# SP schedule that stores the B/C rows of each sequence to DRAM in the selective-scan layer

A Trainium2 kernel in raw Bass, reviewed for correctness before it was run.

## The reference

~~~python
import numpy as np
import jax
import jax.numpy as jnp
def _softmax(x, axis=-1):
    return jax.nn.softmax(x, axis=axis)
def _gelu(x):
    return jax.nn.gelu(x, approximate=True)
def _silu(x):
    return jax.nn.silu(x)
def _sigmoid(x):
    return jax.nn.sigmoid(x)
def _layernorm(x, axis=-1, eps=1e-05):
    m = jnp.mean(x, axis=axis, keepdims=True)
    v = jnp.var(x, axis=axis, keepdims=True)
    return (x - m) / jnp.sqrt(v + eps)
def _scatter_add(tgt, idx, src, axis=0):
    return tgt.at[idx].add(src)
def _segment_sum(src, seg, n):
    return jax.ops.segment_sum(src, seg, n)
kernel_name = 'mk_macaron_d2_jaxref_r8_0274de'
def setup_inputs(seed: int=0):
    np.random.seed(seed)
    _w = jnp.asarray
    def _L0_attn_setup():
        import jax, jax.numpy as jnp
        import numpy as np
        import math
        D_MODEL = 128
        HEAD_DIM = 128
        BATCH, SEQ = (4, 512)
        key = jax.random.key(seed)
        ks = jax.random.split(key, 10)
        s_in = 1.0 / math.sqrt(D_MODEL)
        s_out = 1.0 / math.sqrt(HEAD_DIM)
        x = jax.random.normal(ks[0], (BATCH, SEQ, D_MODEL), dtype=jnp.float32)
        wavelengths = jnp.arange(1, HEAD_DIM + 1, dtype=jnp.float32) * 2.0 * math.pi / HEAD_DIM
        phase_bias = jnp.zeros((HEAD_DIM,), dtype=jnp.float32)
        Wq = jax.random.uniform(ks[1], (HEAD_DIM, D_MODEL), jnp.float32, -s_in, s_in)
        bq = jax.random.uniform(ks[2], (HEAD_DIM,), jnp.float32, -s_in, s_in)
        Wk = jax.random.uniform(ks[3], (HEAD_DIM, D_MODEL), jnp.float32, -s_in, s_in)
        bk = jax.random.uniform(ks[4], (HEAD_DIM,), jnp.float32, -s_in, s_in)
        Wv = jax.random.uniform(ks[5], (HEAD_DIM, D_MODEL), jnp.float32, -s_in, s_in)
        bv = jax.random.uniform(ks[6], (HEAD_DIM,), jnp.float32, -s_in, s_in)
        Wo = jax.random.uniform(ks[7], (D_MODEL, HEAD_DIM), jnp.float32, -s_out, s_out)
        bo = jax.random.uniform(ks[8], (D_MODEL,), jnp.float32, -s_out, s_out)
        return {'x': x, 'wavelengths': wavelengths, 'phase_bias': phase_bias, 'Wq': Wq, 'bq': bq, 'Wk': Wk, 'bk': bk, 'Wv': Wv, 'bv': bv, 'Wo': Wo, 'bo': bo}
    _L0_attn_in = _L0_attn_setup()
    def _L0_ffn_setup():
        import jax, jax.numpy as jnp
        import numpy as np
        NUM_EXPERTS = 8
        TOP_K = 2
        N_EMBD = 128
        B, T = (4, 256)
        key = jax.random.key(seed)
        k_x, k_g, k_e = jax.random.split(key, 3)
        x = jax.random.normal(k_x, (B, T, N_EMBD), dtype=jnp.float32)
        scale = 1.0 / np.sqrt(N_EMBD)
        gate_w = jax.random.uniform(k_g, (NUM_EXPERTS, N_EMBD), dtype=jnp.float32, minval=-scale, maxval=scale)
        expert_w = jax.random.uniform(k_e, (NUM_EXPERTS, N_EMBD, N_EMBD), dtype=jnp.float32, minval=-scale, maxval=scale)
        return {'x': x, 'gate_w': gate_w, 'expert_w': expert_w}
    _L0_ffn_in = _L0_ffn_setup()
    def _L1_attn_setup():
        import jax, jax.numpy as jnp
        import numpy as np
        from jax import lax
        D_MODEL, D_INNER, D_STATE, DT_RANK, D_CONV = (128, 256, 16, 64, 4)
        B, L = (2, 128)
        def _depthwise_conv_same(x, k, b):
            kw = k.shape[0]
            y = lax.conv_general_dilated(x, k, window_strides=(1,), padding=[((kw - 1) // 2, kw // 2)], dimension_numbers=('NWC', 'WIO', 'NWC'), feature_group_count=x.shape[-1])
            return y + b
        def _selective_scan(u, delta, A, Bm, Cm, Dv):
            deltaA = jnp.exp(jnp.einsum('bld,dn->bldn', delta, A))
            deltaB_u = (delta * u)[..., None] * Bm[:, :, None, :]
            dA = jnp.transpose(deltaA, (1, 0, 2, 3))
            dBu = jnp.transpose(deltaB_u, (1, 0, 2, 3))
            Ct = jnp.transpose(Cm, (1, 0, 2))
            h0 = jnp.zeros((u.shape[0], u.shape[2], A.shape[1]), u.dtype)
            def step(h, t):
                dA_t, dBu_t, C_t = t
                h = dA_t * h + dBu_t
                return (h, jnp.einsum('bdn,bn->bd', h, C_t))
            _, ys = lax.scan(step, h0, (dA, dBu, Ct))
            y = jnp.transpose(ys, (1, 0, 2))
            return y + u * Dv
        key = jax.random.key(seed)
        ks = jax.random.split(key, 8)
        f32 = jnp.float32
        return {'inputs': jax.random.normal(ks[0], (B, L, D_MODEL), f32), 'W_in': jax.random.normal(ks[1], (D_MODEL, 2 * D_INNER), f32) / np.sqrt(D_MODEL), 'K_conv': jax.random.normal(ks[2], (D_CONV, 1, D_INNER), f32) / np.sqrt(D_CONV), 'b_conv': jnp.zeros((D_INNER,), f32), 'W_x': jax.random.normal(ks[3], (D_MODEL, DT_RANK + 2 * D_STATE), f32) / np.sqrt(D_MODEL), 'W_dt': jax.random.normal(ks[4], (DT_RANK, D_INNER), f32) / np.sqrt(DT_RANK), 'b_dt': jnp.zeros((D_INNER,), f32), 'A_log': 0.02 * jax.random.normal(ks[5], (D_INNER, D_STATE), f32), 'D': jnp.ones((D_INNER,), f32), 'W_out': jax.random.normal(ks[6], (D_INNER, D_MODEL), f32) / np.sqrt(D_INNER), 'b_out': jnp.zeros((D_MODEL,), f32)}
    _L1_attn_in = _L1_attn_setup()
    def _L1_ffn_setup():
        import jax, jax.numpy as jnp
        import numpy as np
        HIDDEN = 128
        HEAD_DIM = 64
        N_EXPERTS = 16
        MIN_EXPERTS = 2
        B, T = (4, 256)
        def _normalize(x, axis):
            n = jnp.sqrt(jnp.sum(x * x, axis=axis, keepdims=True))
            return x / jnp.maximum(n, 1e-12)
        def _ste(x):
            hard = jax.lax.stop_gradient((x > 0).astype(x.dtype))
            return hard + x - jax.lax.stop_gradient(x)
        def _gating(hidden_states, sim_matrix, gates):
            b, t, c = hidden_states.shape
            flat = hidden_states.reshape(b * t, c)
            logits = _normalize(flat, -1) @ _normalize(sim_matrix, 0) - jax.nn.sigmoid(gates)
            gated = jax.nn.relu(logits)
            mask = _ste(gated)
            inactive = jnp.sum(mask, axis=1) == 0
            _, fb_idx = jax.lax.top_k(logits, MIN_EXPERTS)
            fb = jnp.zeros_like(mask).at[jnp.arange(b * t)[:, None], fb_idx].set(1.0)
            fb_applied = inactive[:, None] & (fb > 0)
            mask = jnp.where(fb_applied, 1.0, mask)
            masked_logits = jnp.where(mask > 0, gated, -jnp.inf)
            return jax.nn.softmax(masked_logits, axis=-1).reshape(b, t, -1)
        key = jax.random.key(seed)
        ks = jax.random.split(key, 6)
        xav_qkv = float(np.sqrt(6.0 / (HIDDEN + HEAD_DIM)))
        return {'hidden_states': jax.random.normal(ks[0], (B, T, HIDDEN), dtype=jnp.float32), 'sim_matrix': jax.random.normal(ks[1], (HIDDEN, N_EXPERTS), dtype=jnp.float32), 'gates': jnp.zeros((N_EXPERTS,), dtype=jnp.float32), 'q_proj': jax.random.uniform(ks[2], (N_EXPERTS, HIDDEN, HEAD_DIM), jnp.float32, -xav_qkv, xav_qkv), 'k_proj': jax.random.uniform(ks[3], (N_EXPERTS, HIDDEN, HEAD_DIM), jnp.float32, -xav_qkv, xav_qkv), 'v_proj': jax.random.uniform(ks[4], (N_EXPERTS, HIDDEN, HEAD_DIM), jnp.float32, -xav_qkv, xav_qkv), 'o_proj': jax.random.uniform(ks[5], (N_EXPERTS, HEAD_DIM, HIDDEN), jnp.float32, -xav_qkv, xav_qkv)}
    _L1_ffn_in = _L1_ffn_setup()
    _d = {'L0_attn_x': _L0_attn_in['x'], 'L0_attn_wavelengths': _L0_attn_in['wavelengths'], 'L0_attn_phase_bias': _L0_attn_in['phase_bias'], 'L0_attn_Wq': _L0_attn_in['Wq'], 'L0_attn_bq': _L0_attn_in['bq'], 'L0_attn_Wk': _L0_attn_in['Wk'], 'L0_attn_bk': _L0_attn_in['bk'], 'L0_attn_Wv': _L0_attn_in['Wv'], 'L0_attn_bv': _L0_attn_in['bv'], 'L0_attn_Wo': _L0_attn_in['Wo'], 'L0_attn_bo': _L0_attn_in['bo'], 'L0_ffn_gate_w': _L0_ffn_in['gate_w'], 'L0_ffn_expert_w': _L0_ffn_in['expert_w'], 'L1_attn_W_in': _L1_attn_in['W_in'], 'L1_attn_K_conv': _L1_attn_in['K_conv'], 'L1_attn_b_conv': _L1_attn_in['b_conv'], 'L1_attn_W_x': _L1_attn_in['W_x'], 'L1_attn_W_dt': _L1_attn_in['W_dt'], 'L1_attn_b_dt': _L1_attn_in['b_dt'], 'L1_attn_A_log': _L1_attn_in['A_log'], 'L1_attn_D': _L1_attn_in['D'], 'L1_attn_W_out': _L1_attn_in['W_out'], 'L1_attn_b_out': _L1_attn_in['b_out'], 'L1_ffn_sim_matrix': _L1_ffn_in['sim_matrix'], 'L1_ffn_gates': _L1_ffn_in['gates'], 'L1_ffn_q_proj': _L1_ffn_in['q_proj'], 'L1_ffn_k_proj': _L1_ffn_in['k_proj'], 'L1_ffn_v_proj': _L1_ffn_in['v_proj'], 'L1_ffn_o_proj': _L1_ffn_in['o_proj']}
    _x0 = _d['L0_attn_x']
    _d['L0_attn_x'] = jax.random.normal(jax.random.fold_in(jax.random.key(seed), 1), (8, 512, 128), dtype=_x0.dtype)
    del _x0
    return _d
def reference(L0_attn_x, L0_attn_wavelengths, L0_attn_phase_bias, L0_attn_Wq, L0_attn_bq, L0_attn_Wk, L0_attn_bk, L0_attn_Wv, L0_attn_bv, L0_attn_Wo, L0_attn_bo, L0_ffn_gate_w, L0_ffn_expert_w, L1_attn_W_in, L1_attn_K_conv, L1_attn_b_conv, L1_attn_W_x, L1_attn_W_dt, L1_attn_b_dt, L1_attn_A_log, L1_attn_D, L1_attn_W_out, L1_attn_b_out, L1_ffn_sim_matrix, L1_ffn_gates, L1_ffn_q_proj, L1_ffn_k_proj, L1_ffn_v_proj, L1_ffn_o_proj):
    def _L0_attn_ref(x, wavelengths, phase_bias, Wq, bq, Wk, bk, Wv, bv, Wo, bo):
        import jax, jax.numpy as jnp
        import numpy as np
        import math
        D_MODEL = 128
        HEAD_DIM = 128
        BATCH, SEQ = (4, 512)
        Q = jnp.einsum('bsd,hd->bsh', x, Wq) + bq
        K = jnp.einsum('bsd,hd->bsh', x, Wk) + bk
        V = jnp.einsum('bsd,hd->bsh', x, Wv) + bv
        inv_w = 1.0 / (wavelengths + 1e-08)
        theta_q = Q * inv_w + phase_bias
        theta_k = K * inv_w + phase_bias
        sim = jnp.einsum('bqh,bkh->bqk', jnp.cos(theta_q), jnp.cos(theta_k)) + jnp.einsum('bqh,bkh->bqk', jnp.sin(theta_q), jnp.sin(theta_k))
        weights = jax.nn.softmax(sim / math.sqrt(HEAD_DIM), axis=-1)
        out = jnp.einsum('bqk,bkh->bqh', weights, V)
        return jnp.einsum('bqh,dh->bqd', out, Wo) + bo
    def _L0_ffn_ref(x, gate_w, expert_w):
        import jax, jax.numpy as jnp
        import numpy as np
        NUM_EXPERTS = 8
        TOP_K = 2
        N_EMBD = 128
        B, T = (4, 256)
        Bb, Tt, C = x.shape
        xf = x.reshape(Bb * Tt, C)
        logits = xf @ gate_w.T
        w, sel = jax.lax.top_k(logits, TOP_K)
        w = jax.nn.softmax(w.astype(jnp.float32), axis=1).astype(xf.dtype)
        n = xf.shape[0]
        w_full = jnp.zeros((n, NUM_EXPERTS), dtype=xf.dtype)
        w_full = w_full.at[jnp.arange(n)[:, None], sel].add(w)
        expert_out = jnp.einsum('nc,edc->ned', xf, expert_w)
        out = jnp.einsum('ne,ned->nd', w_full, expert_out)
        return out.reshape(Bb, Tt, C)
    def _L1_attn_ref(inputs, W_in, K_conv, b_conv, W_x, W_dt, b_dt, A_log, D, W_out, b_out):
        import jax, jax.numpy as jnp
        import numpy as np
        from jax import lax
        D_MODEL, D_INNER, D_STATE, DT_RANK, D_CONV = (128, 256, 16, 64, 4)
        B, L = (2, 128)
        def _depthwise_conv_same(x, k, b):
            kw = k.shape[0]
            y = lax.conv_general_dilated(x, k, window_strides=(1,), padding=[((kw - 1) // 2, kw // 2)], dimension_numbers=('NWC', 'WIO', 'NWC'), feature_group_count=x.shape[-1])
            return y + b
        def _selective_scan(u, delta, A, Bm, Cm, Dv):
            deltaA = jnp.exp(jnp.einsum('bld,dn->bldn', delta, A))
            deltaB_u = (delta * u)[..., None] * Bm[:, :, None, :]
            dA = jnp.transpose(deltaA, (1, 0, 2, 3))
            dBu = jnp.transpose(deltaB_u, (1, 0, 2, 3))
            Ct = jnp.transpose(Cm, (1, 0, 2))
            h0 = jnp.zeros((u.shape[0], u.shape[2], A.shape[1]), u.dtype)
            def step(h, t):
                dA_t, dBu_t, C_t = t
                h = dA_t * h + dBu_t
                return (h, jnp.einsum('bdn,bn->bd', h, C_t))
            _, ys = lax.scan(step, h0, (dA, dBu, Ct))
            y = jnp.transpose(ys, (1, 0, 2))
            return y + u * Dv
        x_and_res = inputs @ W_in
        x, res = jnp.split(x_and_res, 2, axis=-1)
        x = jax.nn.silu(_depthwise_conv_same(x, K_conv, b_conv))
        A = -jnp.exp(A_log)
        x_dbl = inputs @ W_x
        delta, Bm, Cm = jnp.split(x_dbl, [DT_RANK, DT_RANK + D_STATE], axis=-1)
        delta = jax.nn.softplus(delta @ W_dt + b_dt)
        y = _selective_scan(x, delta, A, Bm, Cm, D)
        y = y * jax.nn.silu(res)
        return y @ W_out + b_out
    def _L1_ffn_ref(hidden_states, sim_matrix, gates, q_proj, k_proj, v_proj, o_proj):
        import jax, jax.numpy as jnp
        import numpy as np
        HIDDEN = 128
        HEAD_DIM = 64
        N_EXPERTS = 16
        MIN_EXPERTS = 2
        B, T = (4, 256)
        def _normalize(x, axis):
            n = jnp.sqrt(jnp.sum(x * x, axis=axis, keepdims=True))
            return x / jnp.maximum(n, 1e-12)
        def _ste(x):
            hard = jax.lax.stop_gradient((x > 0).astype(x.dtype))
            return hard + x - jax.lax.stop_gradient(x)
        def _gating(hidden_states, sim_matrix, gates):
            b, t, c = hidden_states.shape
            flat = hidden_states.reshape(b * t, c)
            logits = _normalize(flat, -1) @ _normalize(sim_matrix, 0) - jax.nn.sigmoid(gates)
            gated = jax.nn.relu(logits)
            mask = _ste(gated)
            inactive = jnp.sum(mask, axis=1) == 0
            _, fb_idx = jax.lax.top_k(logits, MIN_EXPERTS)
            fb = jnp.zeros_like(mask).at[jnp.arange(b * t)[:, None], fb_idx].set(1.0)
            fb_applied = inactive[:, None] & (fb > 0)
            mask = jnp.where(fb_applied, 1.0, mask)
            masked_logits = jnp.where(mask > 0, gated, -jnp.inf)
            return jax.nn.softmax(masked_logits, axis=-1).reshape(b, t, -1)
        b, t, c = hidden_states.shape
        rw = _gating(hidden_states, sim_matrix, gates)
        q = jnp.einsum('bte,bted->btd', rw, jnp.einsum('btc,ecd->bted', hidden_states, q_proj))
        k = jnp.einsum('bte,bted->btd', rw, jnp.einsum('btc,ecd->bted', hidden_states, k_proj))
        v = jnp.einsum('bte,bted->btd', rw, jnp.einsum('btc,ecd->bted', hidden_states, v_proj))
        scale = 1.0 / jnp.sqrt(jnp.asarray(HEAD_DIM, dtype=q.dtype))
        scores = jnp.einsum('bqd,bkd->bqk', q, k) * scale
        causal = jnp.tril(jnp.ones((t, t), dtype=bool))
        scores = jnp.where(causal, scores, -jnp.inf)
        attn = jnp.einsum('bqk,bkd->bqd', jax.nn.softmax(scores, axis=-1), v)
        mixed = attn[:, :, None, :] * rw[..., None]
        return jnp.einsum('bted,edc->btc', mixed, o_proj)
    x = L0_attn_x
    x = x + 0.5 * _L0_ffn_ref(_layernorm(x, axis=-1), L0_ffn_gate_w, L0_ffn_expert_w)
    x = x + _L0_attn_ref(_layernorm(x, axis=-1), L0_attn_wavelengths, L0_attn_phase_bias, L0_attn_Wq, L0_attn_bq, L0_attn_Wk, L0_attn_bk, L0_attn_Wv, L0_attn_bv, L0_attn_Wo, L0_attn_bo)
    x = x + 0.5 * _L0_ffn_ref(_layernorm(x, axis=-1), L0_ffn_gate_w, L0_ffn_expert_w)
    x = x + 0.5 * _L1_ffn_ref(_layernorm(x, axis=-1), L1_ffn_sim_matrix, L1_ffn_gates, L1_ffn_q_proj, L1_ffn_k_proj, L1_ffn_v_proj, L1_ffn_o_proj)
    x = x + _L1_attn_ref(_layernorm(x, axis=-1), L1_attn_W_in, L1_attn_K_conv, L1_attn_b_conv, L1_attn_W_x, L1_attn_W_dt, L1_attn_b_dt, L1_attn_A_log, L1_attn_D, L1_attn_W_out, L1_attn_b_out)
    x = x + 0.5 * _L1_ffn_ref(_layernorm(x, axis=-1), L1_ffn_sim_matrix, L1_ffn_gates, L1_ffn_q_proj, L1_ffn_k_proj, L1_ffn_v_proj, L1_ffn_o_proj)
    return x
_drawn_inputs = setup_inputs
def setup_inputs(seed=0):
    import zlib
    import numpy as np
    out = dict(_drawn_inputs(seed))
    spreads = {'L0_attn_phase_bias': (0.0, 0.1),
     'L1_attn_b_conv': (0.0, 0.1),
     'L1_attn_b_dt': (0.0, 0.1),
     'L1_attn_D': (1.0, 0.2),
     'L1_attn_b_out': (0.0, 0.1),
     'L1_ffn_gates': (0.0, 0.1)}
    factors = {}
    for name, (base, spread) in spreads.items():
        noise = np.random.default_rng([zlib.crc32(name.encode()), seed]).standard_normal(out[name].shape)
        drawn = base * np.exp(spread * noise) if base else spread * noise
        out[name] = jnp.asarray(drawn.astype(out[name].dtype))
    for name, factor in factors.items():
        out[name] = (out[name] * factor).astype(out[name].dtype)
    return out
~~~

## The kernel before

This version failed with a data race:

~~~text
RaceCondition: Single-core race (core 0)
WRITE(bc_dram) without proper synchronization with prior op WRITE(bc_dram) that updates bc_out to 16, but this WRITE only waited on bc_out >= 0. Both are SDMA packets (numbered per (queue, engine) ring, over the whole run, in the order their producers registered them): prior is packets on HWDGE queue of SP (qSPDynamicHW) engines 0,1,2,3,4,5,6,7,8,9,10,11,12,13,14,15 (#314 on engine 0); current is packets on HWDGE queue of SP (qSPDynamicHW) engines 0,1,2,3,4,5,6,7,8,9,10,11,12,13,14,15 (#315 on engine 0): same ring (engine 0), but no packet from #314 up to (not including) #315 carries DMB or WB [cut]
Prior Instruction I-713 :  SP DMACopy wait:S[dlt_sb]>=66 out=[dt.float32@bc_dram_set:[[512, 32], [1, 512]]] in=[dt.float32@xnT0_set:[[512, 32], [1, 512]]] queue=qSPDynamicHW mode=Copy oob_is_err=True cce_op=AluOpType.bypass single_packet=False ant_dge_precooked=True  update:S[bc_out]+=16
Current Instruction I-715 :  SP DMACopy wait:S[dlt_sb]>=66 out=[dt.float32@bc_dram_set:[[512, 32], [1, 512]]] in=[dt.float32@xnT0_set:[[512, 32], [1, 512]]] queue=qSPDynamicHW mode=Copy oob_is_err=True cce_op=AluOpType.bypass single_packet=False ant_dge_precooked=True  update:S[bc_out]+=16
~~~

Parts that the change does not touch are left out, as marked.

~~~python
from contextlib import ExitStack
import math
import numpy as np
import concourse.bass as bass
from concourse import mybir
F32 = mybir.dt.float32
BF16 = mybir.dt.bfloat16
ALU = mybir.AluOpType
ACT = mybir.ActivationFunctionType
AX = mybir.AxisListType.X
P = 128
NB = 8
L = 512
NT = L // P
E1 = 8
E2 = 16
HD = 64
NS = 16
DI = 256
NH = DI // P
DR = 64
W3 = 96
EPS = 1e-5
TINY = 1e-24
LOW = -3.0e38
ROUND = 1.5 * 2.0 ** 23
TURN = float(np.nextafter(np.float32(2 * math.pi), np.float32(0)))
HEAD = 64
LEAD = 3
RING = 4
def seen(count):
    return count + HEAD
PAIRS = E2 // 2
UNIT = E2 + PAIRS
AHEAD = 2
# ... lines 36 to 47 left out
CLOCK = range(-UNIT, UNIT * (NB + 1) + 16)
SLOTS = 8
GSLOTS = 16
LOOK = 5
# ... lines 52 to 60 left out
GROUP = 4
GT = GROUP * NT
FFN = NB * E1
HALF = GROUP * E1
FFN_CLOCK = range(-HALF, FFN + 4)
# ... lines 66 to 71 left out
UNITS = NH * NS
ALL = NB * UNITS
ON_POOL = (2, 5, 8, 11, 14)
HRING = 8
DRING = 6
# ... lines 77 to 79 left out
FRONT_IN = {"xT": 7, "dlt": 7, "conv0": 2, "conv1": 2, "z0": 2, "z1": 7, "res0": 2, "res1": 7, "out": 7}
FIRST_IN = {7: 1, 2: 4}
SCAN_CLOCK = range(-UNITS - 16, ALL + 12)
def on_pool(k):
    return k % UNITS // NH in ON_POOL
def products(k, pool):
    return sum(on_pool(i) == pool for i in range(k))
# ... lines 87 to 90 left out
def sum_at(k):
    return max(k + (6 if on_pool(k) else 3), k // UNITS * UNITS + 7)
SUM_ORDER = sorted(range(ALL), key=lambda k: (sum_at(k), k))
SUM_RANK = {k: i + 1 for i, k in enumerate(SUM_ORDER)}
TURNS = sorted([(UNITS * (b - 1) + at, name, b) for b in range(NB) for name, at in (SECOND7 if b == 1 else FRONT7).items()]
               + [(UNITS * (b + 1) + OUT7, "out", b) for b in range(NB)])
BEFORE7 = {}
for i in (2, 7):
# ... lines 99 to 101 left out
def sums_of(b, h):
    return max(SUM_RANK[b * UNITS + NH * s + h] for s in range(NS))
def on_clock(front, front_at, second_at, back=None, back_at=()):
    return ([(back(b), UNITS * (b + 1), back_at) for b in range(NB)] if back else []) + [
        (front(b), UNITS * (b - 1), second_at if b == 1 else front_at) for b in range(1, NB)]
def step(steps, slot, at):
    if slot in at:
# ... lines 109 to 123 left out
def macaron(nc, x, wl, phase, WqT, bq, WkT, bk, Wv, bv, WoT, bo, gateT, expT, W_in, K_conv, b_conv, W_x,
            W_dt, b_dt, A_log, D, W_out, b_out, sim, gates, wqkv, wo2, out):
    with ExitStack() as ctx:
        def sb(name, shape, dt=F32):
            return ctx.enter_context(nc.sbuf_tensor(name, shape, dt))
        progress = []
        def sem(name):
            s = ctx.enter_context(nc.semaphore(name))
            progress.append(s)
            return s
        def plain(name):
            return ctx.enter_context(nc.semaphore(name))
# ... lines 136 to 172 left out
        A = sb("A", [P, NH, NS])
        stats = sb("stats", [P, NT * 6])
        mv = sb("mv", [P, NT, 2])
        ve = sb("ve", [P, NT])
        rstd = sb("rstd", [P, NT])
        nsq = sb("nsq", [P, NT])
        invn = sb("invn", [P, NT])
        xn = sb("xn", [P, NT, P])
        xnT = [sb(f"xnT{i}", [P, L]) for i in range(2)]
        lg, eq, pos, oh1, oh2, wts, rem = (sb(n, [P, NT, E2]) for n in ("lg", "eq", "pos", "oh1", "oh2", "wts", "rem"))
        m1, m2, p1, den, anyon = (sb(n, [P, NT]) for n in ("m1", "m2", "p1", "den", "anyon"))
        ex = sb("ex", [P, NT, E2])
        w3 = sb("w3", [P, NT, W3], BF16)
        wT3 = [sb(f"wT3{i}", [W3, L], BF16) for i in range(3)]
        rev8 = sb("rev8", [P, GT, E1])
        gstats = sb("gstats", [P, GT * 6])
        gmv = sb("gmv", [P, GT, 2])
        gve, grstd, gnmr, gm1, gm2, gp1, gden, gex = (sb(n, [P, GT]) for n in ("gve", "grstd", "gnmr", "gm1", "gm2", "gp1", "gden", "gex"))
        glg, geq, gpos, goh1, goh2, gwts, grem = (sb(n, [P, GT, E1]) for n in ("glg", "geq", "gpos", "goh1", "goh2", "gwts", "grem"))
        grows = sb("grows", [P, P])
        xe = [sb(f"xe{i}", [P, L]) for i in range(RING)]
        both = sb("both", [P, 16, L])
        trn = [both[:, i, :] for i in range(2)]
        whole = [both[:, 2 + i, :] for i in range(2)]
        frac = both[:, 4:8, :]
        feat = both[:, 8:12, :]
        PT = both[:, 12:16, :]
        gxT = [both[:, b, :] for b in range(NB)]
        vext = sb("vext", [P, NT, P + 2])
        rden = sb("rden", [P, NT])
        qk_sb = sb("qk_sb", [P, NT, P])
        v2 = sb("v2", [P, NT, 2, HD])
        qT = sb("qT", [HD, L])
        kT = sb("kT", [HD, L])
        smax = sb("smax", [P, NT])
        nmax = sb("nmax", [P, NT])
        dens = sb("dens", [P, NT])
        prob = [sb(f"prob{i}", [P, L]) for i in range(2)]
        prT = [sb(f"prT{i}", [P, L]) for i in range(2)]
        at2 = sb("at2", [P, L])
        xpad = sb("xpad", [P, L + 4])
        rstd_s, nmr_s = (sb(n, [P, NB, NT]) for n in ("rstd_s", "nmr_s"))
        th = sb("th", [P, L])
        thr = sb("thr", [P, L])
        u2 = [sb(f"u2{i}", [P, NH, L]) for i in range(2)]
        g2 = [sb(f"g2{i}", [P, NH, L]) for i in range(2)]
        dlt = sb("dlt", [DR + 1, L])
        az = sb("az", [P, L])
        ez = sb("ez", [P, L])
        lz = sb("lz", [P, L])
        dt_ = [sb(f"dt{i}", [P, NH, L]) for i in range(2)]
        du = [sb(f"du{i}", [P, NH, L]) for i in range(2)]
        less = sb("less", [64, 32], BF16)
        Bs = prob + prT
        dB = [both[:, i, :] for i in range(DRING)]
        hc = [both[:, DRING + i, :] for i in range(HRING)]
        yg = both[:, DRING + HRING:16, :]
        wide = [t[:, h, :] for t in dt_ + du for h in range(NH)]
        w_rows = nc.dram_tensor("w_rows", [2 * NB, E2, L], F32).ap()
        rows_sb = [t[0:E2, :] for t in (th, thr)]
        gwide = [t[:, h, :] for t in dt_ + du + g2 + u2 for h in range(NH)]
        g_dram = nc.dram_tensor("g_dram", [2 * NB, E1, L], F32).ap()
        bc_dram = nc.dram_tensor("bc_dram", [NB, 2 * NS, L], F32).ap()
        bc_rows = xnT[0][0:2 * NS, :]
        hs = [sb(f"hs{i}", [P, L]) for i in range(HRING - RING)] + xe
        bcT3 = wT3
        Cs = [at2[:], qk_sb[:].rearrange("p j c -> p (j c)")]
        xn_odd = prob[0][:].rearrange("p (j c) -> p j c", j=NT)
        bias_rest, bias_part, bias_own = (t[0:3, 0:P + DI] for t in (az, ez, lz))
        taps = both[:, 8:10, :]
        tap_rows = [hs[0], hs[1]]
        bank = [ctx.enter_context(nc.psum_tensor(f"bank{i}", [P, L], F32)) for i in range(8)]
        decay = [bank[0], bank[6]]
        def front_bank(name, b):
            return bank[FRONT_IN[name] if b else FIRST_IN[FRONT_IN[name]]]
        C_bank = [bank[3], bank[1]]
        x_in = [plain(f"x_in{i}") for i in range(2)]
        w_ffn = plain("w_ffn")
        w_in = plain("w_in")
        set_pool, set_dve, set_pe, set_act = (plain(n) for n in ("set_pool", "set_dve", "set_pe", "set_act"))
        chain_dve = plain("chain_dve")
        chain_pool = plain("chain_pool")
        layer_done = plain("layer_done")
        stored = plain("stored")
        rows_out = plain("rows_out")
        g_out = plain("g_out")
        gwide_in = [plain(f"gwide_in{i}") for i in range(GSLOTS)]
        gT_ps, gT_sb = sem("gT_ps"), sem("gT_sb")
        bc_out = plain("bc_out")
        B_in = [plain(f"B_in{i}") for i in range(RING)]
        C_in = [plain(f"C_in{i}") for i in range(2)]
        rows_ps, rows_made = sem("rows_ps"), sem("rows_made")
        wide_in = [plain(f"wide_in{i}") for i in range(SLOTS)]
        gvar_made, grstd_made, gnmr_made, gex_in, gex_out, gw3_made = (
            sem(n) for n in ("gvar_made", "grstd_made", "gnmr_made", "gex_in", "gex_out", "gw3_made"))
        ln_var = sem("ln_var")
        ln_rstd = sem("ln_rstd")
        sc_var, sc_rstd = sem("sc_var"), sem("sc_rstd")
        xn_made = sem("xn_made")
        xT_ps = sem("xT_ps")
        xT_sb = sem("xT_sb")
        nsq_made = sem("nsq_made")
        invn_made = sem("invn_made")
        lg_ps = sem("lg_ps")
        w3_made = sem("w3_made")
        wT_ps = sem("wT_ps")
        wT_sb = sem("wT_sb")
        bc_ps = sem("bc_ps")
        xe_made = sem("xe_made")
        xe_used = sem("xe_used")
        acc_ps = sem("acc_ps")
        acc_used = sem("acc_used")
        ex_in = sem("ex_in")
        ex_out = sem("ex_out")
        qk_ps, turn_used, frac_made, feat_made, v_ps, v_made, s_ps, p_made = (
            sem(n) for n in ("qk_ps", "turn_used", "frac_made", "feat_made", "v_ps", "v_made", "s_ps", "p_made"))
        qkv_sb, qkT_ps, qkT_sb, sc_ps, nmax_made, prob_made, pT_ps, pT_sb, at_ps, at_sb = (
            sem(n) for n in ("qkv_sb", "qkT_ps", "qkT_sb", "sc_ps", "nmax_made", "prob_made", "pT_ps", "pT_sb", "at_ps", "at_sb"))
        nmr_made, bank7_ps, part_ps, dlt_sb, g_made, th_made, thr_made, u_made, Du_done, ez_made, ln_made, dt_made, gates_made, \
            bcT_sb, C_ps, dA_made, dB_made, h_made, hc_dve, hc_pool, hc_used, yg_made = (
                sem(n) for n in ("nmr_made", "bank7_ps", "part_ps", "dlt_sb", "g_made", "th_made", "thr_made", "u_made", "Du_done", "ez_made",
                                 "ln_made", "dt_made", "gates_made", "bcT_sb", "C_ps",
                                 "dA_made", "dB_made", "h_made", "hc_dve", "hc_pool", "hc_used", "yg_made"))
        loads = [
            (wq_sb[:], WqT), (wk_sb[:], WkT), (wv_sb[:], Wv), (wo_sb[:], WoT),
            (cols[:, 0:1], wl.unsqueeze(1)), (cols[:, 1:2], phase.unsqueeze(1)), (cols[:, 2:3], bq.unsqueeze(1)),
            (cols[:, 3:4], bk.unsqueeze(1)), (cols[:, 4:5], bv.unsqueeze(1)),
            (bo_row[:], bo.unsqueeze(0).to_broadcast([P, P])),
            (bias_rows[:, 0:P], b_out.unsqueeze(0).to_broadcast([3, P])),
            (bias_rows[:, P:P + DI], b_conv.unsqueeze(0).to_broadcast([3, DI])),
            (sig[:], gates.unsqueeze(0).to_broadcast([P, E2])),
            (sim_sb[:], sim), (wqkv_sb[:], wqkv), (wo2_sb[:], wo2),
            (win_sb[:], W_in), (wx_sb[:], W_x), (wdt_sb[0:DR, :], W_dt), (wdt_sb[DR:DR + 1, :], b_dt.unsqueeze(0)),
            (wout_sb[:], W_out.rearrange("(h p) c -> p h c", p=P)),
            (kc[:], K_conv),
            (D_sb[:], D.rearrange("(h p) -> p h", p=P)), (A[:], A_log.rearrange("(h p) n -> p h n", p=P)),
        ]
        ffn_loads = [(gate_sb[:], gateT), (exp_sb[:], expT)]
        LOADED = 16 * len(loads)
        xr = x.rearrange("b (j p) c -> b p j c", p=P)
        outr = out.rearrange("b (j p) c -> b p j c", p=P)
        def tile(b, j):
            return xs[:, bass.ds(b * L + j * P, P)]
        def seq(b):
            return xs[:, bass.ds(b * L, L)]
        def layer_end(eng, layer):
            eng.drain().then_inc(layer_done, 1)
            eng.wait_ge(layer_done, 4 * (layer + 1))
        block = ctx.enter_context(nc.Block())
        @block.sync
        def _(sp):
            def load_x(b):
                sp.dma_start(xs[:, b * L:(b + 1) * L].rearrange("p (j c) -> p j c", j=NT), xr[b]).then_inc(x_in[b // GROUP], 16)
            for b in range(GROUP):
                load_x(b)
            for dst, src in ffn_loads:
                sp.dma_start(dst, src).then_inc(w_ffn, 16)
            for s in progress:
                sp.sem_inc(s, HEAD)
            for b in range(GROUP, NB):
                load_x(b)
            with nc.allow_non_contiguous_dma(reason="small vectors, one element to a partition"):
                for dst, src in loads:
                    sp.dma_start(dst, src).then_inc(w_in, 16)
            def store(b):
                sp.wait_ge(acc_used, seen(5 * NB + b + 1))
                sp.dma_start(outr[b], xs[:, b * L:(b + 1) * L].rearrange("p (j c) -> p j c", j=NT)).then_inc(stored, 16)
            def rows_to_dram(r, b):
                sp.wait_ge(rows_made, seen(r * NB + b + 1))
                sp.dma_start(w_rows[r * NB + b], rows_sb[b % 2]).then_inc(rows_out, 16)
            def widen(r, m):
                n = r * NB * E2 + m
                c, e = divmod(m, E2)
                if e == 0:
                    sp.wait_ge(rows_out, 16 * (r * NB + c + 1))
                if n >= SLOTS:
                    sp.wait_ge(xe_made, seen(expert_before(r, m)))
                else:
                    sp.wait_ge(xe_made, seen(2 * FFN - GSLOTS + n + 1))
                sp.dma_start(wide[n % SLOTS], w_rows[r * NB + c, e:e + 1, :].to_broadcast([P, L])).then_inc(wide_in[n % SLOTS], 16)
            def bc_to_dram(b):
                sp.wait_ge(dlt_sb, seen(2 * (b + 1)))
                sp.dma_start(bc_dram[b], bc_rows).then_inc(bc_out, 16)
            def widen_B(s):
                b, e = divmod(s, NS)
                if e == 0:
                    sp.wait_ge(bc_out, 16 * (b + 1))
                if s == 0:
                    sp.wait_ge(at_ps, seen(NT * NB))
                if s >= RING:
                    sp.wait_ge(dB_made, seen(NH * (s + 1 - RING)))
                sp.dma_start(Bs[s % RING][:], bc_dram[b, e:e + 1, :].to_broadcast([P, L])).then_inc(B_in[s % RING], 16)
            def widen_C(s):
                b, e = divmod(s, NS)
                n = states_on_pool(s)
                if n >= 2:
                    sp.wait_ge(hc_pool, seen(NH * (n - 1)))
                else:
                    sp.wait_ge(xe_made, seen(2 * FFN + NB * UNIT))
                sp.dma_start(Cs[n % 2], bc_dram[b, NS + e:NS + e + 1, :].to_broadcast([P, L])).then_inc(C_in[n % 2], 16)
            def scan():
                bc_to_dram(0)
                for U in SCAN_CLOCK:
                    if (U - 5 if U < UNITS - 5 else U + 4) % UNITS == 0 and 0 <= (U + 4) // UNITS + 1 < NB:
                        bc_to_dram((U + 4) // UNITS + 1)
                    if U % 2 and 0 <= (U + 9) // 2 < NB * NS:
                        widen_B((U + 9) // 2)
                    if U % 2 == 0 and 0 <= (U + 6) // 2 < NB * NS and (U + 6) // 2 % NS in ON_POOL:
                        widen_C((U + 6) // 2)
            def ffn(r):
                for n in range(r * FFN, (r + 1) * FFN):
                    b, e = divmod(n, E1)
                    if b % GROUP == 0 and e == 0:
                        sp.wait_ge(gT_sb, seen(b // GROUP + 1))
                        for q in range(GROUP):
                            sp.dma_start(g_dram[b + q].rearrange("e (j t) -> j e t", j=NT), grows[q * NT * E1:(q + 1) * NT * E1, :]).then_inc(g_out, 16)
                    if e == 0:
                        sp.wait_ge(g_out, 16 * (b // GROUP + 1) * GROUP)
                    if n >= GSLOTS:
                        sp.wait_ge(xe_made, seen(n + 1 - GSLOTS))
                    sp.dma_start(gwide[n % GSLOTS], g_dram[b, e:e + 1, :].to_broadcast([P, L])).then_inc(gwide_in[n % GSLOTS], 16)
            ffn(0)
            ffn(1)
            for r in range(2):
                if r:
                    scan()
                sent = 0
                for u in CLOCK:
                    if (u - 18) % UNIT == 0 and 0 <= (u - 18) // UNIT + 1 < NB:
                        rows_to_dram(r, (u - 18) // UNIT + 1)
                    while sent < NB * E2 and sent // E2 * UNIT + sent % E2 <= u + LOOK:
                        widen(r, sent)
                        sent += 1
                    if r and (u - 4) % UNIT == 0 and 0 <= (u - 4) // UNIT - 2 < NB - 1:
                        store((u - 4) // UNIT - 2)
            store(NB - 1)
            sp.wait_ge(stored, 16 * NB)
        @block.gpsimd
        def _(pool):
            chain = Chain(pool, chain_pool)
            chain.link(pool.memset(ident[:], 0.0))
            pool.affine_select(out=ident[:], in_=ident[:], compare_op=ALU.not_equal, fill=1.0, base=0,
                               pattern=[[-1, P]], channel_multiplier=1).then_inc(set_pool, 1)
            chain.link(pool.memset(half_neg[:], -0.5))
            chain.link(pool.memset(pick32[:], 0.0))
            for part in range(3):
                chain.link(pool.affine_select(out=pick32[:], in_=pick32[:], compare_op=ALU.not_equal, fill=1.0,
                                              base=-32 * part, pattern=[[-1, 32]], channel_multiplier=1))
            chain.link(pool.iota(rev8[:], pattern=[[0, GT], [-1, E1]], base=E2, channel_multiplier=0,
                                 allow_small_or_imprecise_dtypes=True))
            pool.memset(w3[:], 0.0).then_inc(set_pool, 1)
            def rest_of_constants():
                chain.link(pool.memset(ones[:], 1.0))
                chain.link(pool.memset(causal[:], 0.0))
                chain.link(pool.affine_select(out=causal[:], in_=causal[:], compare_op=ALU.is_ge, fill=LOW, base=0,
                                              pattern=[[-1, P]], channel_multiplier=1))
                chain.link(pool.iota(rev[:], pattern=[[0, NT], [-1, E2]], base=E2, channel_multiplier=0,
                                     allow_small_or_imprecise_dtypes=True))
                for m in (xpad[:, 0:1], xpad[:, L + 1:L + 4]):
                    chain.link(pool.memset(m, 0.0))
                chain.link(pool.memset(ones3[:], 1.0))
                chain.link(pool.memset(dlt[DR:DR + 1, :], 1.0))
                pool.memset(vext[:, :, P:P + 2], 1.0).then_inc(set_pool, 1)
                pool.wait_ge(w_in, LOADED)
                pool.tensor_copy(taps.rearrange("p a c -> p (a c)").rearrange("p (k c) -> p k c", c=P),
                                 kc[:].rearrange("p h k -> p (h k)").unsqueeze(2).to_broadcast([P, NH * 4, P])).then_inc(set_pool, 1)
                pool.wait_ge(set_dve, 4)
                pool.tensor_tensor(simn[:], simq[:], half_neg[:], ALU.pow).then_inc(set_pool, 1)
                pool.wait_ge(set_act, 5)
                scan_weights()
            def group_rstd(r, G):
                pool.wait_ge(gvar_made, seen(r * 2 + G + 1))
                pool.tensor_tensor(grstd[:], gve[:], half_neg[:, 0:GT], ALU.pow).then_inc(grstd_made, 1)
            def rstd_of(g):
                pool.wait_ge(ln_var, seen(norm_at(g) + 1))
                pool.tensor_tensor(rstd[:], ve[:], half_neg[:, 0:NT], ALU.pow).then_inc(ln_rstd, 1)
            def invn_of(n):
                pool.wait_ge(nsq_made, seen(n + 1))
                pool.tensor_tensor(invn[:], nsq[:], half_neg[:, 0:NT], ALU.pow).then_inc(invn_made, 1)
            def scan_rstd(b):
                pool.wait_ge(sc_var, seen(b + 1))
                pool.tensor_tensor(rstd_s[:, b, :], ve[:], half_neg[:, 0:NT], ALU.pow).then_inc(sc_rstd, 1)
            def norms(layer):
                for b in range(1 if layer == 3 else 0, NB):
                    rstd_of(layer * NB + b)
                    if layer in (3, 5):
                        invn_of((layer // 4) * NB + b)
                    if layer == 3 and b >= LEAD:
                        scan_rstd(b - LEAD)
                if layer == 3:
                    for b in range(NB - LEAD, NB):
                        if b == NB - 1:
                            finish(scan(4, early=True))
                        scan_rstd(b)
            def scan(layer, early=False):
                def front(b):
                    for h in range(NH):
                        pool.wait_ge(dt_made, seen(NH * b + h + 1))
                        pool.wait_ge(u_made, seen(NH * b + h + 1))
                        pool.tensor_tensor(du[b % 2][:, h, :], dt_[b % 2][:, h, :], u2[b % 2][:, h, :], ALU.mult).then_inc(gates_made, 1)
                        yield
                if early:
                    return front(0)
                def dB_of(k):
                    b, s, h = k // UNITS, k // NH, k % NH
                    if k % UNITS < NH:
                        pool.wait_ge(gates_made, seen(NH * b + h + 1))
                    pool.wait_ge(B_in[s % RING], 16 * (s // RING + 1))
                    if k >= DRING:
                        pool.wait_ge(h_made, seen(k + 1 - DRING))
                    pool.tensor_tensor(dB[k % DRING], du[b % 2][:, h, :], Bs[s % RING][:], ALU.mult).then_inc(dB_made, 1)
                def times_C(k):
                    n = states_on_pool(k // NH)
                    pool.wait_ge(C_in[n % 2], 16 * (n // 2 + 1))
                    pool.wait_ge(h_made, seen(k + 1))
                    if k >= HRING:
                        pool.wait_ge(hc_used, seen(SUM_RANK[k - HRING]))
                    pool.tensor_tensor(hc[k % HRING], hs[k % HRING][:], Cs[n % 2], ALU.mult).then_inc(hc_pool, 1)
                steps = on_clock(front, (15, 18), (17, 19))
                for U in SCAN_CLOCK:
                    if 0 <= U + 3 < ALL:
                        dB_of(U + 3)
                    for k in (U - 4, U - 3):
                        if 0 <= k < ALL and on_pool(k) and U == k + 3 + k % NH:
                            times_C(k)
                    due(steps, U)
            def scan_weights():
                for k in range(4):
                    pool.tensor_tensor(wcv[:, k, :], win_sb[:, 0:DI], tap_rows[k // 2][:, (k % 2) * DI:(k % 2 + 1) * DI], ALU.mult)
                pool.tensor_tensor(Dmat[:], ident[:].unsqueeze(1).to_broadcast([P, NH, P]), D_sb[:].unsqueeze(2).to_broadcast([P, NH, P]), ALU.mult)
                link = chain.link
                link(pool.tensor_copy(bias3[:], bias_rows[:]))
                link(pool.tensor_tensor(bias_rest, bias_rows[:], bias3[:], ALU.subtract))
                link(pool.tensor_tensor(bias_own, bias3[:], ident[0:3, 0:1].to_broadcast([3, P + DI]), ALU.mult))
                for part in (1, 2):
                    link(pool.tensor_copy(bias3[:], bias_rest))
                    link(pool.tensor_tensor(bias_rest, bias_rest, bias3[:], ALU.subtract))
                    link(pool.tensor_tensor(bias_part, bias3[:], ident[0:3, part:part + 1].to_broadcast([3, P + DI]), ALU.mult))
                    link(pool.tensor_tensor(bias_own, bias_own, bias_part, ALU.add))
                link(pool.tensor_copy(bias3[:], bias_own))
                link(pool.tensor_copy(bout3[:].rearrange("p (j c) -> p j c", j=NT), bias3[:, 0:P].unsqueeze(1).to_broadcast([3, NT, P])))
            for layer in range(6):
                if layer in (0, 2):
                    for G in range(NB // GROUP):
                        group_rstd(layer // 2, G)
                    if layer == 0:
                        rest_of_constants()
                    else:
                        rstd_of(3 * NB)
                        invn_of(0)
                elif layer == 4:
                    scan(layer)
                else:
                    norms(layer)
                layer_end(pool, layer)
        @block.scalar
        def _(act):
            act.preload_act_table_set("exp_and_others")
            def xT_copy(g, par, reader=None, count=None, ps=0):
                act.wait_ge(xT_ps, seen(g + 1))
                if reader is not None:
                    act.wait_ge(reader, seen(count))
                act.activation(xnT[par][:], bank[ps][:], ACT.Copy).then_inc(xT_sb, 1)
            def ffn(layer, r):
                def front(G):
                    def normed(s):
                        g = layer * NB + GROUP * G + s
                        act.wait_ge(gnmr_made, seen(2 * r + G + 1))
                        act.wait_ge(xT_ps, seen(g - 1))
                        for j in range(NT):
                            k = NT * s + j
                            act.activation((xn_odd if s % 2 else xn)[:, j, :], tile(GROUP * G + s, j), ACT.Identity,
                                           bias=gnmr[:, k:k + 1], scale=grstd[:, k:k + 1]).then_inc(xn_made, 1)
                    def turned(s):
                        b = GROUP * G + s
                        act.wait_ge(xT_ps, seen(layer * NB + b + 1))
                        act.activation(gxT[b], bank[0][:], ACT.Copy).then_inc(xT_sb, 1)
                    normed(0)
                    yield
                    normed(1)
                    yield
                    turned(0)
                    normed(2)
                    yield
                    turned(1)
                    normed(3)
                    yield
                    turned(2)
                    yield
                    turned(3)
                    yield
                    act.wait_ge(gex_in, seen(2 * r + G + 1))
                    act.activation(gex[:], gm2[:], ACT.Exp).then_inc(gex_out, 1)
                    yield
                    act.wait_ge(gT_ps, seen(2 * r + G + 1))
                    act.wait_ge(g_out, 16 * GROUP * (2 * r + G))
                    act.activation(grows[:], bank[1][:, 0:P], ACT.Copy).then_inc(gT_sb, 1)
                    yield
                def prep():
                    act.wait_ge(w_in, LOADED)
                    act.activation(sig[:], sig[:], ACT.Exp, scale=-1.0).then_inc(set_act, 1)
                    act.activation(A[:], A[:], ACT.Exp).then_inc(set_act, 1)
                    act.wait_ge(set_pe, 1)
                    act.activation(wvo[:], bank[0][:, 0:P], ACT.Copy).then_inc(set_act, 1)
# ... lines 577 to 601 left out
            def routed(layer, r, early=False):
# ... lines 603 to 651 left out
                for u in CLOCK:
                    if u % UNIT == E2 and 0 <= u < UNIT * NB:
                        qkv_copies(u // UNIT)
                    due(steps, u)
            def scan(layer, early=False):
# ... lines 657 to 712 left out
                def decay_of(k):
                    b, s, h = k // UNITS, k // NH % NS, k % NH
                    if s == 0:
                        act.wait_ge(dt_made, seen(NH * b + h + 1))
# ... lines 717 to 729 left out
        def _(pe):
# ... lines 731 to 742 left out
            def ffn(layer, r):
                base = r * FFN
                def front(G):
# ... lines 746 to 752 left out
                    def scored(s):
# ... lines 754 to 758 left out
                        m.then_inc(lg_ps, 1)
                    if layer == 0 and G == 0:
                        pe.wait_ge(set_pool, 1)
                    turned(0)
# ... lines 763 to 798 left out
                def unit(u):
                    b, e = divmod(u, E1)
                    pe.wait_ge(xe_made, seen(base + u + 1))
                    if e == 0 and b > 1:
                        pe.wait_ge(acc_used, seen(layer * NB + b - 1))
                    for j in range(NT):
                        m = pe.matmul(bank[7 - b % 2][:, j * P:(j + 1) * P], xe[u % RING][:, j * P:(j + 1) * P], exp_sb[:, e, :],
                                      start=(e == 0 and j == 0), stop=(e == E1 - 1 and j == NT - 1))
                    m.then_inc(xe_used, 1)
                steps = ffn_clock(front, (7, 8, 9, 10, 11, 12, 20), (prep(), HALF, (5, 9)) if layer == 0 else (routed(3, 0, early=True), HALF, (6, 8, 20, 23)))
# ... lines 809 to 812 left out
            def attention(layer):
# ... lines 814 to 827 left out
                def main(b, par, ahead):
# ... lines 829 to 838 left out
                    for k in range(NT):
                        pe.wait_ge(p_made, seen(NT * b + k + 1))
                        for j in range(NT):
                            m = pe.matmul(bank[(7, 1)[j // 2]][:, (j % 2) * (P + 2):(j % 2 + 1) * (P + 2)],
                                          PT[:, k, j * P:(j + 1) * P], vext[:, k, :],
                                          start=(k == 0 and j % 2 == 0), stop=(k == NT - 1 and j % 2 == 1))
                    m.then_inc(acc_ps, 1)
                    finish(ahead)
                overlapped(front, main)
            def routed(layer, r, early=False):
# ... lines 849 to 927 left out
                def unit(i, b, e):
# ... lines 929 to 931 left out
                    for j in range(NT):
                        x_e = xe[i % RING][:, j * P:(j + 1) * P]
                        if e < E2:
                            m = pe.matmul(bank[4 + j // 2][:, (j % 2) * 3 * HD:(j % 2 + 1) * 3 * HD], x_e, wqkv_sb[:, e, :],
                                          start=(e == 0 and j % 2 == 0), stop=(e == E2 - 1 and j % 2 == 1))
                        else:
                            m = pe.matmul(bank[7][:, j * P:(j + 1) * P], x_e, wo2_sb[:, e - E2, :],
                                          start=(e == E2 and j == 0), stop=(e == UNIT - 1 and j == NT - 1))
                    m.then_inc(xe_used, 1)
                def spread(c, k):
# ... lines 942 to 949 left out
                for u in CLOCK:
                    i = unit_at(u)
                    ahead = unit_at(u + AHEAD)
                    if ahead is not None and (u + AHEAD) % UNIT >= E2:
                        spread((u + AHEAD) // UNIT - 1, (u + AHEAD) % UNIT - E2)
                    if i is not None:
                        unit(i, *divmod(u, UNIT))
                    due(steps, u)
            def scan(layer, early=False):
# ... lines 959 to 1019 left out
                def back(b):
                    into_bank7("out", b)
                    pe.matmul(front_bank("out", b)[:], ones3[:, 0:P], bout3[:], start=True, stop=False)
                    for h in range(NH):
                        pe.wait_ge(yg_made, seen(NH * b + h + 1))
                        for j in range(NT):
                            m = pe.matmul(front_bank("out", b)[:, j * P:(j + 1) * P], yg[:, h, j * P:(j + 1) * P], wout_sb[:, h, :],
                                          start=False, stop=(h == NH - 1 and j == NT - 1))
                    m.then_inc(acc_ps, 1)
                    yield
# ... lines 1030 to 1043 left out
                def sum_of(k):
                    pool = on_pool(k)
                    pe.wait_ge(hc_pool if pool else hc_dve, seen(products(k + 1, pool)))
                    pe.matmul(bank[4 + k % NH][:], ident[:], hc[k % HRING], start=False, stop=(SUM_RANK[k] == sums_of(k // UNITS, k % NH))).then_inc(hc_used, 1)
                steps = on_clock(front, (-11, -9, -8, -7, -4, -1, 0, 2, 9, 12, 15, 17), (-2, 0, 1, 2, 4, 6, 7, 8, 12, 14, 16, 18), back, (OUT7,))
                for U in SCAN_CLOCK:
                    for h in range(NH):
                        if 0 <= U < ALL and U % UNITS == 5 + h:
                            skip_u(U // UNITS, h)
                    for k in range(max(0, U - 8), min(ALL, U)):
                        if sum_at(k) == U:
                            sum_of(k)
                    if 0 <= U + 1 < ALL and U % 2 and not on_pool(U + 1):
                        spread_C((U + 1) // 2)
                    due(steps, U)
# ... lines 1059 to 1063 left out
        def _(dve):
# ... lines 1065 to 1114 left out
            def ffn(layer, r):
# ... lines 1116 to 1196 left out
                for u in FFN_CLOCK:
                    if 0 <= u < FFN:
# ... lines 1199 to 1204 left out
                        dve.tensor_tensor(xe[u % RING][:], gxT[b], gwide[n % GSLOTS], ALU.mult).then_inc(xe_made, 1)
                    if u >= E1 and u % E1 == 2:
                        residual(u // E1 - 1)
                    due(steps, u)
# ... lines 1209 to 1323 left out
            def scan(layer, early=False):
# ... lines 1325 to 1371 left out
                for U in SCAN_CLOCK:
                    if 0 <= U < ALL:
                        scan_of(U)
                    if 0 <= U - 1 < ALL and not on_pool(U - 1):
                        times_C(U - 1)
                    due(steps, U)
# ... lines 1378 to 1381 left out
def kernel(**inputs):
# ... lines 1383 to 1401 left out
    for name, v in laid.items():
        v = _np.ascontiguousarray(v)
        arrays[f"in_{name}_dram"] = v
        args.append(nc.dram_tensor(f"in_{name}_dram", v.shape, _mybir.dt.from_np(v.dtype), kind="ExternalInput").ap())
    args.append(nc.dram_tensor("out_0_dram", (8, 512, 128), _mybir.dt.float32, kind="ExternalOutput").ap())
# ... lines 1407 to 1410 left out
~~~

## The change

The scan layer keeps the B and C rows of each sequence in `bc_rows`, stores them to `bc_dram`, and broadcasts single rows back to all partitions. Sequence 0 is prepared early, during the routed layer before the scan, so its rows are stored once ahead of the clock loop. Sequence 1 has its own later front schedule and is stored at clock 5. Sequences 2 to 7 keep the regular place, four clocks before their predecessor's units begin, so each of the eight rows is written exactly once.

~~~diff
--- before.py
+++ after.py
@@ -372,9 +372,11 @@
                 sp.dma_start(Cs[n % 2], bc_dram[b, NS + e:NS + e + 1, :].to_broadcast([P, L])).then_inc(C_in[n % 2], 16)
             def scan():
                 bc_to_dram(0)
                 for U in SCAN_CLOCK:
-                    if (U - 5 if U < UNITS - 5 else U + 4) % UNITS == 0 and 0 <= (U + 4) // UNITS + 1 < NB:
+                    if U == 5:
+                        bc_to_dram(1)
+                    if (U + 4) % UNITS == 0 and 2 <= (U + 4) // UNITS + 1 < NB:
                         bc_to_dram((U + 4) // UNITS + 1)
                     if U % 2 and 0 <= (U + 9) // 2 < NB * NS:
                         widen_B((U + 9) // 2)
                     if U % 2 == 0 and 0 <= (U + 6) // 2 < NB * NS and (U + 6) // 2 % NS in ON_POOL:
~~~

## The check

The check is the build for the chip, then a run in the instruction-level simulator with its race detector on. The run must end, and the outputs must be finite and agree with the reference within bounds. The ways it can end:

A. it passes
B. a data race: two accesses to the same memory (SBUF, PSUM or DRAM) that nothing orders, a PSUM bank conflict among them
C. a semaphore race: a wait that different increments can meet, or an increment or clear that is not ordered with a wait and can change what the wait sees
D. deadlock or hang: instructions wait on each other for ever, whether the build finds the cycle, the simulator stops, or the run times out
E. NaN or inf turns up in an output or on the way
F. wrong values: finite, but they differ from the reference by more than the check allows
G. a read of memory that was never written or still holds another tile's data, or an access out of bounds
H. the build refuses the kernel: no space, an operand or instruction that the hardware rules do not allow, or a check of the builder such as low-precision accumulation
I. the chip stops the program with an error

## The review, before the run

**The changed condition.** `UNITS` is 32 and `SCAN_CLOCK` is range(-48, 268). The old expression was true at U = -27 as well as U = 5. At -27, `(U + 4) // UNITS + 1` is 0, so sequence 0 was stored twice, which is the reported race.

The new code stores 0 before the loop and 1 at U = 5. With `2 <= (U + 4) // UNITS + 1 < NB` it stores 2..7 at U = 28, 60, 92, 124, 156, 188. That is eight stores, each once, for a final `bc_out` of 128.

**`bc_out` waits.** `widen_B(0)` falls at U = -9 and waits 16. `widen_B(16)` falls at U = 23 and waits 32, after the store at 5 and before the one at 28. Each later store is likewise issued after SP has waited out the one before, so no two are in flight on `bc_out`. `widen_C` of a sequence comes after its first `widen_B`: U = -2 against -9, and 30 against 23. Safe.

**Deadlock at U = 5.** SP waits `dlt_sb` for 4 increments there. PE's sequence 1 front runs at -2, 0, 1, 2, 4, and the earliest sum is at clock 7. By then SP has issued B rows up to s = 6 (k up to 13), so the scan has enough to reach that point. No cycle is visible.

**B and C buffers.** `Bs` reuse waits `dB_made` at `NH * (s + 1 - RING)`. `Cs` reuse waits `hc_pool`. Both counts fit. The next overwrite of `bc_rows` must wait on `bc_out`; that line is in the omitted ACT code.

**PSUM in the scan, which the earlier run never reached.** The eight banks are assigned as follows:
- decay: 0 and 6
- C: `C_bank = [bank[3], bank[1]]`
- y accumulation: `bank[4 + k % NH]`, so 4 and 5
- front and out: 2 and 7

`front_bank` returns `bank[FRONT_IN[name] if b else FIRST_IN[FRONT_IN[name]]]`. The substitution 7→1, 2→4 suits sequence 0's front, which runs early while the routed layer holds bank 7.

But `back(b)` also uses it: `pe.matmul(front_bank("out", b)[:], ones3[:, 0:P], bout3[:], start=True, stop=False)`. For b = 0 this is `FIRST_IN[7]`, so bank 1. `back(0)` does not run early; it runs at clock 32 + `OUT7`, in the middle of sequence 1's scan. At that point bank 1 is a live C bank.

**Numbers.** PE spreads C at odd U for s = (U+1)//2. If banks alternate over the DVE states, bank 1 is filled at U = 37 (k = 38, 39) and again at U = 43. DVE reads it in `times_C`. PE learns that those reads are done only from `sum_of`, at U = 41 and 42.

An out matmul before 42 therefore overwrites C values that DVE may still be reading. One at 42 is followed at 43 by a spread over the projection, before anything visible makes PE wait for DVE's residual read (`acc_used`). `into_bank7` by its name orders bank 7's users, not bank 1's. Choosing the bank by s % 2 moves the free window but leaves it only a few clocks wide.

The Trainium skill's PSUM page says accesses by two engines to one bank and quadrant must be ordered by semaphore. Here two separate protocols share bank 1. The race detector should report this as PE against DVE; without it, the C product or sequence 0's output would be wrong.

**Least trusted place.** `front_bank("out", 0)` in `back`. An omitted wait in `spread_C` or `into_bank7` could rescue it. The rest of the early front and the sequence 1 schedule are also unexercised.

**Numerics and shapes.** These are unchanged. The store is [32, 512] to [32, 512] in F32.

A 0.22, B 0.62, C 0.02, D 0.05, E 0.01, F 0.05, G 0.02, H 0.005, I 0.005

Forecast: B.

## The result

The version failed with a data race.

~~~text
PsumBankConflict: PSUM bank conflict (core 0): DVE READ(bank1) and the earlier PE WRITE(bank1) both use PSUM bank 1, partitions 0-31, and nothing orders them: the earlier instruction is PE instruction #2288 and engine DVE is only synchronized with PE instructions through #2281. Two engines may not access one 2048-byte PSUM bank within the same 32-partition quadrant at the same time, reads included and whether or not their bytes overlap (here partitions 0-127 on PE and 0-127 on DVE): the bank is one single-ported RAM per partition and the hardware does not arbitrate. On trn2 the NEFF runs to completion and NRT reports TRAINIUM_NC_ERROR_TYPE_PSUM_COLLISION (NRT_EXEC_COMPLETED_WITH_ERR, code 1004), a colliding read can return corrupted data and a colliding Activation or DVE write is mostly dropped; measured for every pairing of a PE write, an Activation read or write and a DVE read or write in one block, clean across quadrants and across banks. Order the two with a semaphore wait, or put them on different banks. (neuron-cc's scheduler fences such pairs, in a pass concourse does not run; Tile serializes the accesses to each PSUM bank.)
Prior Instruction I-8040 :  PE Matmult wait:S[bcT_sb]>=73 out=[dt.float32@bank1_set:[[512, 128], [1, 512]]] in=[dt.bfloat16@bout3_set:[[512, 3], [1, 512]], dt.bfloat16@ones3_set:[[512, 3], [1, 128]]] start_tensor_calc=True stop_tensor_calc=False tile_size=(32, 128) tile_position=(0, 0) 
Current Instruction I-13914 : DVE TensorTensor wait:S[hc_used]>=93 out=[dt.float32@both_set+6144:[[8192, 128], [1, 512]]] in=[dt.float32@xe2_set:[[512, 128], [1, 512]], dt.float32@bank1_set:[[512, 128], [1, 512]]] op=AluOpType.mult  update:S[hc_dve]++1
~~~

## The repair

A later version passed the same check. Against the failing version:

~~~diff
--- before.py
+++ after.py
@@ -238,19 +238,19 @@
         bcT3 = wT3
         Cs = [at2[:], qk_sb[:].rearrange("p j c -> p (j c)")]
         xn_odd = prob[0][:].rearrange("p (j c) -> p j c", j=NT)
         bias_rest, bias_part, bias_own = (t[0:3, 0:P + DI] for t in (az, ez, lz))
         taps = both[:, 8:10, :]
         tap_rows = [hs[0], hs[1]]
         bank = [ctx.enter_context(nc.psum_tensor(f"bank{i}", [P, L], F32)) for i in range(8)]
         decay = [bank[0], bank[6]]
         def front_bank(name, b):
-            return bank[FRONT_IN[name] if b else FIRST_IN[FRONT_IN[name]]]
+            return bank[FRONT_IN[name] if b or name == "out" else FIRST_IN[FRONT_IN[name]]]
         C_bank = [bank[3], bank[1]]
         x_in = [plain(f"x_in{i}") for i in range(2)]
         w_ffn = plain("w_ffn")
         w_in = plain("w_in")
         set_pool, set_dve, set_pe, set_act = (plain(n) for n in ("set_pool", "set_dve", "set_pe", "set_act"))
         chain_dve = plain("chain_dve")
         chain_pool = plain("chain_pool")
         layer_done = plain("layer_done")
         stored = plain("stored")
~~~

## Why

**The fault.** `front_bank` gives sequence 0 substitute banks: `return bank[FRONT_IN[name] if b else FIRST_IN[FRONT_IN[name]]]`. With `"out": 7` and `FIRST_IN = {7: 1, 2: 4}`, `front_bank("out", 0)` is bank 1.

`back(0)` does not run early with sequence 0's front. `on_clock` schedules it from `UNITS * (b + 1)` at `OUT7`, which is clock 32 + `OUT7`, inside sequence 1's scan. There bank 1 is half of `C_bank = [bank[3], bank[1]]`.

**The PE side of the message.** I-8040 writes bank 1 from `bout3` and `ones3` with start set and stop clear. That is the first matmul of `back`. Only b = 0 can send it to bank 1.

**The DVE side.**
- I-13914 reads `xe2` and bank 1 and writes `both` at element 6144, and 6144 / 512 = 12.
- `hc[i]` is `both[:, DRING + i, :]` with `DRING` 6, so the output is `hc[6]`. `xe2` is `hs[6]`, so k % 8 = 6.
- The wait `hc_used` >= 93 is 64 + 29. The Pool product's printed wait has the form `SUM_RANK[k - HRING]`; the DVE body is left out, and the same form is assumed.
- The sums of k = 0 to 27 fall at clocks up to 30 and take ranks 1 to 28. The sum of k = 30 falls at 33 and has rank 29. So k = 38, a product of DVE clock 39.

**The order.** PE fills C for k = 38 and 39 at clock 37 through `spread_C((U + 1) // 2)`, state 19. By the printed lines, PE next learns that the product of k = 38 is done at `sum_of(38)`, clock 41, through `hc_dve`. The projection matmul must lie between these two points.
- After the sum of 38, the DVE read would already be ordered before it.
- Before the spread, a DVE wait on that spread (the body is left out) would have covered #2288.

The projection therefore starts at a clock from 37 to 40, so `OUT7` is 5 to 8 by inference. Its printed wait, `bcT_sb` >= 73, is not on the DVE products. The tool agrees: DVE is synchronized with PE only through #2281, and the matmul is #2288.

**Relation to the change.** The edit on SP removed the double store of sequence 0; this run reports a different fault. The edit touches neither `front_bank` nor `back`, so the bank fault was already in the version before.

**The repair.** One line changes: `return bank[FRONT_IN[name] if b or name == "out" else FIRST_IN[FRONT_IN[name]]]`. Now `out` of sequence 0 uses bank 7, as it does for every other sequence. The names of the early front keep their substitutes for b = 0.

The turn list already counted this user: `TURNS` holds `(UNITS * (b + 1) + OUT7, "out", b) for b in range(NB)`, and `back` calls `into_bank7("out", b)`. By these names the ordering was made for bank 7, while the write went to bank 1.

The repair is a cure, because sequence 0's projection no longer writes bank 1 while the scan uses it for C. The later version passed the whole check. Nothing else in the repair differs.

**Not settled.** The exact value of `OUT7`, which instruction #2281 is, and the body of `into_bank7` are in lines left out.

## On a chip

It can do harm: the Trainium skill's page "PSUM — Partial Sum Buffer" reports that two engines on one bank and quadrant at once raise an error and that colliding reads mostly return wrong data. By the code there is a second harm even without an exact collision. The projection matmul overwrites all 512 columns of bank 1, so a product that reads after it takes projection values in place of C.

## The review in hindsight

The forecast was right in both letter and place. The deciding step was to evaluate `front_bank("out", 0)` to bank 1 and then ask at which clock `back(0)` runs. Comparing "clock 32 + `OUT7`" with `C_bank` showed two users of one bank.

The count that followed was borne out. The review named the spread at U = 37 for k = 38 and 39, and the sums at 41 and 42 as the first sign to PE that DVE had finished. The instruction in the message works out to k = 38.

It also held that `into_bank7` orders the users of bank 7 and not those of bank 1, by the name alone. The printed `TURNS` list, which includes `"out"` for b = 0, was further evidence for that and was not used. It is not proof, since the list also ranges over b = 0 for the front, whose banks are substituted.

The review left 0.22 on a pass and named an omitted wait in `spread_C` or `into_bank7` as what could rescue the code. That doubt was fair, and no real flaw shows.

## What to carry to other kernels

When a helper picks another buffer or bank for the first trip of a loop, evaluate it for every caller and ask at what time each caller runs. A substitute that is free during an early prologue may be in use when the same trip's later stage runs. Check that the wait taken before a write guards the bank actually written, not the one used on other trips. When an edit clears the first error of a run, read the stages after it as unproven code.
